# A change to a kernel

A Trainium2 kernel in Tile. Each change is traced through the code before it is run; then its result is given, and at the end why.

## The reference

~~~python
import numpy as np
import jax
import jax.numpy as jnp
def _softmax(x, axis=-1):
    return jax.nn.softmax(x, axis=axis)
def _gelu(x):
    return jax.nn.gelu(x, approximate=True)
def _silu(x):
    return jax.nn.silu(x)
def _sigmoid(x):
    return jax.nn.sigmoid(x)
def _layernorm(x, axis=-1, eps=1e-05):
    m = jnp.mean(x, axis=axis, keepdims=True)
    v = jnp.var(x, axis=axis, keepdims=True)
    return (x - m) / jnp.sqrt(v + eps)
def _scatter_add(tgt, idx, src, axis=0):
    return tgt.at[idx].add(src)
def _segment_sum(src, seg, n):
    return jax.ops.segment_sum(src, seg, n)
kernel_name = 'mk_gnn_preln_d1_gnn_r8_e1dc40'
def setup_inputs(seed: int=0):
    np.random.seed(seed)
    _w = jnp.asarray
    def _rec_inputs():
        import jax
        import jax.numpy as jnp
        _gk = jax.random.key(seed)
        x = -0.000202 + 1 * jax.random.normal(jax.random.fold_in(_gk, 1), (12500, 128), jnp.float32)
        src = jax.random.randint(jax.random.fold_in(_gk, 2), (200000,), 0, 12500, jnp.int32)
        dst = jax.random.randint(jax.random.fold_in(_gk, 3), (200000,), 0, 12500, jnp.int32)
        _o = jnp.argsort(dst, stable=True)
        src = src[_o]
        dst = dst[_o]
        edge_attr_128 = -8.16379e-05 + 0.999858 * jax.random.normal(jax.random.fold_in(_gk, 12), (200000, 128), jnp.float32)
        edge_weight = jax.random.uniform(jax.random.fold_in(_gk, 13), (200000,), jnp.float32, 0.0, 0.999998)
        return (x, src, dst, edge_attr_128, edge_weight)
    x, src, dst, edge_attr_128, edge_weight = _rec_inputs()
    def _L0_gnn_setup():
        import jax, jax.numpy as jnp
        import numpy as np
        N_NODES = 6250
        N_EDGES = 100000
        D = 128
        EPS = 1e-12
        key = jax.random.key(seed)
        ks = jax.random.split(key, 12)
        s = 1.0 / np.sqrt(D)
        return {'node_features': jax.random.normal(ks[0], (N_NODES, D), jnp.float32), 'edge_features': jax.random.normal(ks[1], (N_EDGES, D), jnp.float32), 'src': jax.random.randint(ks[2], (N_EDGES,), 0, N_NODES, jnp.int32), 'dst': jax.random.randint(ks[3], (N_EDGES,), 0, N_NODES, jnp.int32), 'edge_weight_raw': jax.random.uniform(ks[4], (N_EDGES,), jnp.float32), 'W_pool': jax.random.normal(ks[5], (D, D), jnp.float32) * s, 'b_pool': jnp.zeros((D,), jnp.float32), 'W1_self': jax.random.normal(ks[6], (D, D), jnp.float32) * s, 'W1_neigh': jax.random.normal(ks[7], (D, D), jnp.float32) * s, 'b1': jnp.zeros((D,), jnp.float32), 'W2_self': jax.random.normal(ks[8], (D, D), jnp.float32) * s, 'W2_neigh': jax.random.normal(ks[9], (D, D), jnp.float32) * s, 'b2': jnp.zeros((D,), jnp.float32)}
    _L0_gnn_all = _L0_gnn_setup()
    _L0_gnn_in = {k: v for k, v in _L0_gnn_all.items() if k in ('W_pool', 'b_pool', 'W1_self', 'W1_neigh', 'b1', 'W2_self', 'W2_neigh', 'b2')}
    del _L0_gnn_all
    return {'x': x, 'src': src, 'dst': dst, 'edge_attr_128': edge_attr_128, 'edge_weight': edge_weight, 'L0_gnn_W_pool': _L0_gnn_in['W_pool'], 'L0_gnn_b_pool': _L0_gnn_in['b_pool'], 'L0_gnn_W1_self': _L0_gnn_in['W1_self'], 'L0_gnn_W1_neigh': _L0_gnn_in['W1_neigh'], 'L0_gnn_b1': _L0_gnn_in['b1'], 'L0_gnn_W2_self': _L0_gnn_in['W2_self'], 'L0_gnn_W2_neigh': _L0_gnn_in['W2_neigh'], 'L0_gnn_b2': _L0_gnn_in['b2']}
def reference(x, src, dst, edge_attr_128, edge_weight, L0_gnn_W_pool, L0_gnn_b_pool, L0_gnn_W1_self, L0_gnn_W1_neigh, L0_gnn_b1, L0_gnn_W2_self, L0_gnn_W2_neigh, L0_gnn_b2):
    import jax
    import jax.numpy as jnp
    def _L0_gnn_ref(node_features, edge_features, src, dst, edge_weight_raw, W_pool, b_pool, W1_self, W1_neigh, b1, W2_self, W2_neigh, b2):
        import jax, jax.numpy as jnp
        import numpy as np
        N_NODES = 6250
        N_EDGES = 100000
        D = 128
        EPS = 1e-12
        N = node_features.shape[0]
        deg = jax.ops.segment_sum(jnp.ones_like(edge_weight_raw), dst, num_segments=N)
        wsum = jax.ops.segment_sum(edge_weight_raw, dst, num_segments=N)
        w = edge_weight_raw / jnp.maximum(wsum, EPS)[dst]
        feat = jax.nn.relu(node_features @ W_pool + b_pool)
        msg = feat[src] * w[:, None]
        neigh = jax.ops.segment_max(msg, dst, num_segments=N)
        neigh = jnp.where(deg[:, None] > 0, neigh, 0.0)
        rst = node_features @ W1_self + neigh @ W1_neigh + b1
        nrm = jnp.linalg.norm(rst, axis=1, keepdims=True)
        rst = rst / jnp.maximum(nrm, EPS)
        h = jax.nn.relu(rst)
        msg2 = h[src] * w[:, None]
        neigh2 = jax.ops.segment_sum(msg2, dst, num_segments=N) / jnp.maximum(deg, 1.0)[:, None]
        out = jax.nn.relu(h @ W2_self + neigh2 @ W2_neigh + b2)
        return out
    h = jnp.maximum(_layernorm(x, axis=-1), 0.0)
    x = x + _L0_gnn_ref(h, edge_attr_128, src, dst, edge_weight, L0_gnn_W_pool, L0_gnn_b_pool, L0_gnn_W1_self, L0_gnn_W1_neigh, L0_gnn_b1, L0_gnn_W2_self, L0_gnn_W2_neigh, L0_gnn_b2)
    return x
_drawn_inputs = setup_inputs
def setup_inputs(seed=0):
    import zlib
    import numpy as np
    out = dict(_drawn_inputs(seed))
    spreads = {'L0_gnn_b_pool': (0.0, 0.8), 'L0_gnn_b1': (0.0, 0.8), 'L0_gnn_b2': (0.0, 0.1)}
    factors = {'edge_weight': 8.0, 'L0_gnn_W_pool': 8.0, 'L0_gnn_W1_neigh': 8.0, 'L0_gnn_W2_neigh': 8.0}
    for name, (base, spread) in spreads.items():
        noise = np.random.default_rng([zlib.crc32(name.encode()), seed]).standard_normal(out[name].shape)
        drawn = base * np.exp(spread * noise) if base else spread * noise
        out[name] = jnp.asarray(drawn.astype(out[name].dtype))
    for name, factor in factors.items():
        out[name] = (out[name] * factor).astype(out[name].dtype)
    return out
~~~

## The kernel

This version passes the check below. Parts that the changes do not touch are left out, as marked.

~~~python
from contextlib import ExitStack
import concourse.bass as bass
import concourse.tile as tile
from concourse import mybir
from concourse._compat import with_exitstack
F32 = mybir.dt.float32
BF16 = mybir.dt.bfloat16
I16 = mybir.dt.int16
I32 = mybir.dt.int32
U8 = mybir.dt.uint8
AF = mybir.ActivationFunctionType
OP = mybir.AluOpType
AX = mybir.AxisListType
PSUM = bass.MemoryType.PSUM
DRAM = bass.MemoryType.DRAM
P = 128
D = 128
G = 512
Q = 4
LW = 48
LAG = 4
NEG = -3.0e38
LN_EPS = 1e-5
TINY = 1e-12
PAST = 1 << 20
SLOW_B = 64
ROW_SHIFT = 9
BL = 8
XC = 8
FIRST = 8
@with_exitstack
def gnn_kernel(ctx, tc, x, src, dst, ew, w_pool, b_pool, w1s, w1n, b1, w2s, w2n, b2, out):
    nc = tc.nc
    N = x.shape[0]
    E = src.shape[0]
    HI = -(-N // P)
    NP = HI * P
    NF = N // P
    GF, TAIL = divmod(E, G)
    NG = GF + 1
    NT = -(-NG // P)
    RHO = N * G / E
    assert GF > FIRST and TAIL > 0 and TAIL % Q == 0 and E % SLOW_B == 0 and D == x.shape[1]
    const = ctx.enter_context(tc.tile_pool(name="const", bufs=1))
    dram = ctx.enter_context(tc.tile_pool(name="dram", bufs=1, space=DRAM))
    feat_d = dram.tile([NP, D], F32, name="feat_d")
    h_d = dram.tile([NP, D], F32, name="h_d")
    keep_d = dram.tile([NT * P, G], BF16, name="keep_d")
    s_d = dram.tile([2, NP], F32, name="s_d")
    hT = const.tile([P, HI, P], F32)
    agg = const.tile([P, NP + LW], F32)
    srcT = const.tile([P, NT, Q, P], I32)
    ewT = const.tile([P, NT, Q, P], F32)
    w2T = const.tile([P, NT, Q, P], F32)
    locT = const.tile([P, NT, Q, P], BF16)
    lastT = const.tile([P, NT, Q // 2, P], F32)
    invT = const.tile([P, NT, Q // 2, P], F32)
    bases = const.tile([1, NT * P], I32)
    unfit = const.tile([1, 1], I32)
    W = {name: const.tile([P, D], F32, name=f"w_{name}") for name in ("pool", "1s", "1n", "2s", "2n")}
    bp_all, b1_all, b2_all = (const.tile([P, D], F32, name=f"b_{i}") for i in range(3))
    ident = const.tile([P, P], F32)
    cols = const.tile([P, 2, LW], F32)
    both = ExitStack()
    rp = both.enter_context(tc.tile_pool(name="rows", bufs=1))
    gp = both.enter_context(tc.tile_pool(name="eg", bufs=FIRST))
    prep = ExitStack()
    wk = prep.enter_context(tc.tile_pool(name="n0", bufs=2))
    ps = prep.enter_context(tc.tile_pool(name="n0p", bufs=2, space=PSUM))
    prep.enter_context(tc.manual_schedule())
    def node_groups():
        for t0 in range(0, HI, Q):
            yield t0, min(Q, HI - t0)
    def rows_of(a, t0, n):
        whole = min(n, NF - t0)
        if whole > 0:
            yield slice(0, whole), P, a[t0 * P:(t0 + whole) * P, :].rearrange("(q p) d -> p q d", p=P)
        if whole < n:
            yield slice(n - 1, n), N - NF * P, a[NF * P:N, :][:, None, :]
    dr = rp.tile([P, NT, G + 2], I32)
    er = rp.tile([P, NT, G], F32)
    sr = w2T.bitcast(I32).rearrange("p t q n -> p t (q n)")
    nc.vector.memset(sr[:, NT - 1, :], 0)
    nc.vector.memset(dr[:, NT - 1, :], PAST)
    nc.vector.memset(dr[0:1, 0, 0:1], -1)
    nc.vector.memset(er[:, NT - 1, :], 0.0)
    def load_edges(eng, a, tl, lead, t):
        o, k, row = t * P * G, min(P, GF - t * P), 0
        if lead and t == 0:
            eng.dma_start(tl[0:1, 0, 1:], a[None, 0:G + 1])
            row, o, k = 1, G, k - 1
# ... lines 92 to 103 left out
    def load_x(t0, n):
        for q, p, view in rows_of(x, t0, min(n, HI - t0)):
            nc.sync.dma_start(xs[:p, t0 + q.start:t0 + q.stop, :], view)
# ... lines 107 to 115 left out
    bp_col = rp.tile([P, 1], F32)
    nc.sync.dma_start(bp_col, b_pool[:, None])
    def load_rest():
        for t in range(1, NT):
            load_edges(nc.sync, src, sr, 0, t)
            yield
        for name, w in (("1s", w1s), ("1n", w1n), ("2s", w2s), ("2n", w2n)):
            nc.sync.dma_start(W[name], w)
            yield
        for tl, b in ((b1_all, b1), (b2_all, b2)):
            nc.sync.dma_start(tl, b[None, :].to_broadcast([P, D]))
        for t in range(1, NT):
            yield
            load_edges(nc.sync, dst, dr, 1, t)
            yield
            load_edges(nc.sync, ew, er, 0, t)
    diff = wk.tile([P, P], F32, bufs=1)
# ... lines 133 to 138 left out
    need = rp.tile([P, NT], F32)
# ... lines 140 to 144 left out
    for name, at in (("up", 1), ("up_wrap", 1 - P), ("down", -1), ("down_wrap", P - 1)):
        shift[name] = rp.tile([P, P], F32, name=f"shift_{name}")
        nc.vector.tensor_scalar(shift[name], diff, float(at), None, op0=OP.is_equal)
    nc.vector.tensor_scalar(need, need, RHO, None, op0=OP.mult)
    sums = rp.tile([P, NT + 2], F32)
    counts = rp.tile([P, NT + 2], F32)
    heads = rp.tile([P, NT + 2], F32)
    bad = rp.tile([P, NT, 5], F32)
    for tl in (sums, counts, heads):
        nc.vector.memset(tl, 0.0)
    ones_r = rp.tile([P, G], BF16)
    nc.vector.memset(ones_r, 1.0)
    def work(name, n=G, dtype=F32):
        return rp.tile([P, n], dtype, name=f"r_{name}")
    def columns(get, f, n):
        pt = get()
        for j in range(n):
            nc.tensor.transpose(pt[:, j, :], f[:, j * P:(j + 1) * P], ident)
        return pt[:, :n, :]
    def carried(get, a, t, near, wrap, step):
        pe = get()[:, 0, 0:1]
        nc.tensor.matmul(pe, shift[near], a[:, t + 1:t + 2], start=True, stop=False)
        nc.tensor.matmul(pe, shift[wrap], a[:, t + 1 + step:t + 2 + step], start=False, stop=True)
        return pe
    def backwards(a):
        return bass.AP(tensor=a.tensor, offset=a.offset + G - 1, ap=[list(a.ap[0]), [-1, G]])
    def pairs(a):
        return a.rearrange("p (c two) -> p c two", two=2)
    def beside(get, f):
        pt = get().rearrange("p q n -> p (q n)")
        nc.scalar.activation(pt, f, AF.Copy)
        return pt
    def at_pairs(out, f, op):
        nc.vector.tensor_reduce(out, pairs(f), axis=AX.X, op=op)
    def edges1(get, t):
        before, cur, behind = (dr[:, t, i:i + G] for i in range(3))
        begin = work("first", 1)
        nc.vector.tensor_copy(begin, cur[:, 0:1])
        less = work("real", 1)
        nc.vector.tensor_scalar(less, begin, 1.0, None, op0=OP.subtract)
        pn = beside(get, cur)
        yield
        goes = work("goes", dtype=BF16)
        nc.vector.tensor_tensor(goes, pn, before, OP.is_equal)
        keep = work("keep", dtype=BF16)
        nc.vector.tensor_scalar(keep, goes, 1.0, -NEG, op0=OP.subtract, op1=OP.mult)
        nc.sync.dma_start(keep_d[t * P:(t + 1) * P, :], keep)
        yield
        last = work("last", dtype=BF16)
        nc.vector.tensor_tensor(last, pn, behind, OP.not_equal)
        yield
        loc = work("f1")
        nc.vector.scalar_tensor_tensor(loc, pn, less, last, op0=OP.subtract, op1=OP.mult)
        yield
        pe = get()[0:1, 0, :]
        nc.tensor.matmul(pe, begin, ident, start=True, stop=True)
        yield
        nc.vector.tensor_copy(bases[0:1, t * P:(t + 1) * P], pe)
        pt = columns(get, er[:, t, :], Q)
        yield
        nc.scalar.activation(ewT[:, t], pt, AF.Copy)
        yield
        pw = beside(get, er[:, t, :])
        yield
        nc.vector.tensor_tensor_scan(pw, goes, pw, 0.0, op0=OP.mult, op1=OP.add)
        nc.vector.tensor_copy(sums[:, t + 1:t + 2], pw[:, G - 1:G])
        yield
        pe = carried(get, sums, t, "up", "up_wrap", -1)
        yield
        first = work("first", 1)
        nc.vector.tensor_copy(first, pe)
        yield
        pw = beside(get, er[:, t, :])
        yield
        nc.vector.tensor_tensor_scan(pw, goes, pw, first, op0=OP.mult, op1=OP.add)
        yield
        nc.vector.tensor_tensor(er[:, t, :], pw, last, OP.mult)
        yield
        fw = work("f0")
        two, inv = fw[:, :G // 2], fw[:, G // 2:]
        at_pairs(two, loc, OP.max)
        yield
        at_pairs(inv, er[:, t, :], OP.add)
        pt = columns(get, two, Q // 2)
        yield
        nc.vector.tensor_scalar(inv, inv, TINY, None, op0=OP.max)
        nc.vector.reciprocal(inv[:, :G // 4], inv[:, :G // 4])
        yield
        nc.scalar.activation(lastT[:, t], pt, AF.Copy)
        yield
        nc.vector.reciprocal(inv[:, G // 4:], inv[:, G // 4:])
        pt = columns(get, inv, Q // 2)
        yield
        nc.scalar.activation(invT[:, t], pt, AF.Copy)
    def edges2(get, t):
        before, cur, behind = (dr[:, t, i:i + G] for i in range(3))
        begin = work("first", 1)
        nc.vector.tensor_copy(begin, cur[:, 0:1])
        pn = beside(get, cur)
# ... lines 244 to 251 left out
        nc.vector.tensor_scalar(loc, pn, begin, None, op0=OP.subtract)
        yield
        pt = columns(get, loc, Q)
# ... lines 255 to 281 left out
        pn = beside(get, cur)
# ... lines 283 to 303 left out
        pt = columns(get, bw, Q)
# ... lines 305 to 307 left out
        before, cur, behind = (dr[:, t, i:i + G] for i in range(3))
        begin = work("first", 1)
        nc.vector.tensor_copy(begin, cur[:, 0:1])
        pn = beside(get, cur)
# ... lines 312 to 337 left out
    def verdict(get):
        all_bad = work("first", 1)
        nc.vector.tensor_reduce(all_bad, bad, axis=AX.XY, op=OP.max)
        pu = get()[0:1, 0, 0:1]
        nc.tensor.matmul(pu, all_bad, ones_f, start=True, stop=True)
        yield
        nc.vector.tensor_copy(unfit, pu)
    ones_f = rp.tile([P, 1], F32)
    nc.vector.memset(ones_f, 1.0)
    eps = rp.tile([P, 1], F32)
    nc.vector.memset(eps, LN_EPS)
    def pq():
        return ps.tile([P, Q, P], F32, name="pq")
    def sources():
        for t in range(NT):
            f = wk.tile([P, G], F32, name="sf")
            nc.vector.tensor_copy(f, sr[:, t, :])
            pt = columns(pq, f, Q)
            yield
            nc.scalar.activation(srcT[:, t], pt, AF.Copy)
            yield
    def edges_of(g):
        ne = G if g < GF else TAIL
        return *divmod(g, P), ne, [(j, min(P, ne - j * P)) for j in range(-(-ne // P))]
    def gather(pool, table_d, g, byrow=None, only=None, gt=None):
        t, r, ne, chunks = edges_of(g)
        if gt is None:
            gt = pool.tile([P, Q, D], F32, name="gt")
        for j, k in chunks if only is None else chunks[only:only + 1]:
            if j == 0 and byrow and byrow.takes(g):
                continue
            nc.gpsimd.indirect_dma_start(
                out=gt[:k, j, :], out_offset=None, in_=table_d[:, :],
                in_offset=bass.IndirectOffsetOnAxis(ap=srcT[:k, t, j, r:r + 1], axis=0))
        return gt
    gts = {}
    raws = {}
    def raw_stats(r):
        mv = rp.tile([P, Q, 2], F32, name="raw_mv", bufs=2)
        for q in range(Q):
            st = rp.tile([P, 6], F32, name="raw_st", bufs=2)
            nc.vector.bn_stats(st, gts[r][:, q, :])
            nc.vector.bn_aggr(mv[:, q, :], st)
        rstd = rp.tile([P, Q], F32, name="raw_rstd", bufs=2)
        nc.scalar.activation(rstd, mv[:, :, 1], AF.Sqrt, bias=eps)
        raws[r] = mv, rstd
    def raw_rows(get, r):
        mv, rstd = raws.pop(r)
        nc.vector.reciprocal(rstd, rstd)
        off = rp.tile([P, Q], F32, name="raw_off", bufs=2)
        nc.vector.scalar_tensor_tensor(off, mv[:, :, 0], -1.0, rstd, op0=OP.mult, op1=OP.mult)
        pt = raws[r] = get()
        for q in range(Q):
            nc.scalar.activation(gts[r][:, q, :], gts[r][:, q, :], AF.Relu, bias=off[:, q:q + 1],
                                 scale=rstd[:, q:q + 1])
            nc.tensor.transpose(pt[:, q, :], gts[r][:, q, :], ident)
    def raw_product(get, r):
        nc.scalar.activation(gts[r], raws.pop(r), AF.Copy)
        pf = raws[r] = get()
        nc.tensor.matmul(pf.rearrange("p q n -> p (q n)"), W["pool"],
                         gts.pop(r).rearrange("p q n -> p (q n)"), start=True, stop=True)
    first_edges = edges1(pq, 0)
    source_steps = sources()
    rest = load_rest()
    groups = list(node_groups())
    offs, rstds, pts, pfs = ({} for _ in range(4))
    raw_chunks = [(r, j) for r in range(FIRST) for j in range(Q)]
    def split_bias():
        hi, mid = (wk.tile([P, D], BF16, name=f"b_{k}", bufs=1) for k in ("hi", "mid"))
        low, acc = (wk.tile([P, D], F32, name=f"b_{k}", bufs=1) for k in ("low", "acc"))
        nc.vector.tensor_copy(hi, bp_all)
        nc.vector.tensor_tensor(low, bp_all, hi, OP.subtract)
        nc.vector.tensor_copy(mid, low)
        nc.vector.tensor_tensor(low, low, mid, OP.subtract)
        nc.vector.tensor_scalar(acc, hi, ident[:, 0:1], None, op0=OP.mult)
        for k, part in ((1, mid), (2, low)):
            nc.vector.scalar_tensor_tensor(acc, part, ident[:, k:k + 1], acc, op0=OP.mult, op1=OP.add)
        rows = wk.tile([P, Q, D], BF16, name="b_rows", bufs=1)
        nc.vector.tensor_copy(rows, acc[:, None, :].to_broadcast([P, Q, D]))
        return rows
    for i in range(len(groups) + 3):
        at = [groups[i - k] if 0 <= i - k < len(groups) else None for k in range(4)]
        if at[3]:
            t0, n = at[3]
            pf = pfs.pop(i - 3)
            fr = wk.tile([P, Q, D], F32, name="fr", bufs=3)
            if i % 4 == 3:
                nc.scalar.activation(fr[:, :n, :], pf[:, :n, :], AF.Relu)
            else:
                nc.vector.tensor_scalar(fr[:, :n, :], pf[:, :n, :], 0.0, None, op0=OP.max)
            nc.sync.dma_start(feat_d[t0 * P:(t0 + n) * P, :].rearrange("(q p) d -> p q d", p=P),
                              fr[:, :n, :])
        if at[2]:
            t0, n = at[2]
            nc.scalar.activation(hT[:, t0:t0 + n, :], pts.pop(i - 2)[:, :n, :], AF.Copy)
            pf = pfs[i - 2] = ps.tile([P, Q, D], F32, name="pf")
# ... lines 434 to 436 left out
        if at[1]:
# ... lines 438 to 440 left out
            off = wk.tile([P, Q], F32, name="off")
            nc.vector.tensor_tensor(off, offs.pop(i - 1), rstd, OP.mult)
            xn = wk.tile([P, Q, D], F32, name="xn")
            pt = pts[i - 1] = ps.tile([P, Q, P], F32, name="pt")
# ... lines 445 to 449 left out
        if at[0]:
            t0, n = at[0]
            mv = wk.tile([P, Q, 2], F32, name="mv")
            if n < Q:
                nc.vector.memset(mv, 1.0)
            for q in range(n):
                st = wk.tile([P, 6], F32, name="st")
                nc.vector.bn_stats(st, xs[:, t0 + q, :])
                nc.vector.bn_aggr(mv[:, q, :], st)
            rstd = rstds[i] = wk.tile([P, Q], F32, name="rstd")
            nc.scalar.activation(rstd, mv[:, :, 1], AF.Sqrt, bias=eps)
            offs[i] = ps.tile([P, Q], F32, name="neg")
            nc.vector.tensor_scalar(offs[i], mv[:, :, 0], -1.0, None, op0=OP.mult)
        if 2 <= i < 22:
            next(first_edges, None)
# ... lines 465 to 468 left out
        if i < 2 or i >= len(groups) - 4:
            next(source_steps, None)
        if i >= 2:
            n = 2 if i < len(groups) else len(raw_chunks)
            for r, j in raw_chunks[:n]:
                gts[r] = gather(gp, x, r, only=j, gt=gts.get(r))
            raw_chunks = raw_chunks[n:]
        k = i - len(groups)
        if k == 1:
            raw_rows(pq, 0)
        if k == 2:
            nc.scalar.activation(gts[0], raws.pop(0), AF.Copy)
            pf = pq()
            nc.tensor.matmul(pf.rearrange("p q n -> p (q n)"), W["pool"],
                             gts[0].rearrange("p q n -> p (q n)"), start=True, stop=True)
            nc.scalar.activation(gts[0], pf, AF.Relu, bias=bp_col)
        if k in (0, 1):
            raw_stats(k)
    for steps in (first_edges, rest, source_steps):
        for _ in steps:
            pass
    prep.close()
    def background():
        for t in range(1, NT):
            yield P * t - 4, edges1, t
        for t in range(NT):
            yield NG, edges2, t
        for t in reversed(range(NT)):
            yield NG, edges3, t
        for t in range(NT):
            yield NG, fitness, t
        yield NG, lambda get, t: verdict(get), 0
    def pairs_of(g):
        t, r, ne, _ = edges_of(g)
        return t, r, ne, [(j, min(P, ne // 2 - j * P)) for j in range(-(-ne // (2 * P)))]
    class Rows:
        def __init__(self, pool, table_d, every, share, first, end):
# ... lines 506 to 509 left out
            self.ri = pool.tile([64, P], I32, name="ri", bufs=1)
# ... lines 511 to 522 left out
        def takes(self, g):
            return g % self.every == 0 and self.first <= g < self.end
        def turn(self, i):
            for g, lead, step in ((i + self.every + 2, -1, self.shift), (i + self.every + 3, -2, self.load)):
                if i == lead:
                    step(self.first)
                elif i >= 0 and self.takes(g) and not (self.early and g == self.first):
                    step(g)
        def load(self, g):
            r = g // self.every % 2 * 32
            self.index[g] = self.ri[r:r + 1, :]
            nc.sync.dma_start(self.index[g], src[None, g * G:g * G + P])
        def shift(self, g):
            nc.vector.tensor_scalar(self.index[g], self.index[g], ROW_SHIFT, None, op0=OP.logical_shift_left)
        def rows(self, i, engine):
            for g, eng, r, rb in self.plan.get(i, ()):
                if eng is not engine:
                    continue
                if g not in self.tiles:
                    self.tiles[g] = self.pool.tile([P, D], F32, name="ga", bufs=2)
                ga, ri = self.tiles[g].bitcast(U8), self.index[g]
                _, at = nc.values_load_multi_w_load_instructions(
                    ri[0:1, r:r + rb], [eng.engine], min_val=0, max_val=(N - 1) << ROW_SHIFT,
                    skip_runtime_bounds_check_because="sources of edges are nodes, as the gathers have it")
                for k in range(rb):
                    eng.dma_start(ga[r + k:r + k + 1, :], self.bytes[None, bass.ds(at[k], 4 * D)])
        def tile(self, g):
            return self.tiles.pop(g)
    def turns(behind):
        out = {}
        g = i = 0
        for n in range(HI):
            while g < NG - 1 and (g + 1 - LAG) * RHO < (n + 1) * P:
                g += 1
            i = max(i + 1, g + behind)
            out[i] = n
        return out
    held = {}
    def window_at(engine, g):
        if g % BL == 0:
            _, held[engine] = nc.values_load_multi_w_load_instructions(
                bases[0:1, g:min(g + BL, NG)], [engine], min_val=0, max_val=N - 1,
                skip_runtime_bounds_check_because="destinations of edges are nodes, as the gathers have it")
        return held[engine][g % BL]
    own = {}
    def linear(ps, t, nT, self_w, neigh_w):
        po = own.pop(t, None)
        if po is None:
            po = ps.tile([P, D], F32, name="pn")
            linear_own(po, t, self_w)
        nc.tensor.matmul(po, nT, W[neigh_w], start=False, stop=True)
        return po
    def linear_own(po, t, self_w):
        nc.tensor.matmul(po, hT[:, t, :], W[self_w], start=True, stop=False)
    def nodes1(wk, ps, t, nT, store=True):
        po = linear(ps, t, nT, "1s", "1n")
        yield
        r = wk.tile([P, D], F32)
        nc.vector.tensor_tensor(r, po, b1_all, OP.add)
        yield
        sq = wk.tile([P, D], F32)
        ss = wk.tile([P, 1], F32)
# ... lines 585 to 589 left out
        h = wk.tile([P, D], F32)
# ... lines 591 to 596 left out
        ph = ps.tile([P, P], F32, name="pn")
# ... lines 598 to 600 left out
    def x_rows(wk, t, bufs):
        (q, p, view), = rows_of(x, t, 1)
        xr = wk.tile([P, D], F32, name="xr", bufs=bufs)
        nc.sync.dma_start(xr[:p, :], view[:, 0, :])
        return xr
    def nodes2(wk, ps, t, nT, xr):
        po = linear(ps, t, nT, "2s", "2n")
        yield
        (q, p, view), = rows_of(out, t, 1)
        o = wk.tile([P, D], F32)
        nc.vector.tensor_tensor(o[:p, :], po[:p, :], b2_all[:p, :], OP.add)
        nc.vector.scalar_tensor_tensor(o[:p, :], o[:p, :], 0.0, xr[:p, :], op0=OP.max, op1=OP.add)
        nc.sync.dma_start(view[:, 0, :], o[:p, :])
    def stages(steps):
        for _ in steps:
            pass
    with tc.manual_schedule(), tc.tile_pool(name="ew", bufs=3) as wk, \
            tc.tile_pool(name="ep", bufs=2, space=PSUM) as ps:
        jobs = [(due, job(lambda: ps.tile([P, Q, P], F32, name="pq", bufs=1), t)) for due, job, t in background()]
        def side_step():
            while jobs:
                due, steps = jobs[0]
                if next(steps, jobs) is jobs:
                    jobs.pop(0)
                elif i < due:
                    break
        kts, pms, scs, sels, prs, rws, pas = ({} for _ in range(7))
        turn = turns(6)
        busy = {}
        def keep_rows(g):
            n = min(2, NG - g)
            kt = wk.tile([P, 2, G], BF16, name="kt")
            rows = keep_d[g:g + n, :]
            nc.sync.dma_start(kt[:, :n, :], bass.AP(tensor=rows.tensor, offset=rows.offset,
                                                    ap=[[0, P], [G, n], [1, G]]))
            for k in range(n):
                kts[g + k] = kt[:, k, :]
        def begin_node():
            if i in turn:
                n = turn[i]
                st = nodes1(wk, ps, n, agg[:, n * P:(n + 1) * P])
                next(st)
                busy[i + 1, 1] = st
        def window_copy(g):
            if 0 <= g < NG:
                at = window_at(mybir.EngineType.Activation, g)
                nc.scalar.activation(agg[:, bass.ds(at, LW)], pas.pop(g), AF.Copy)
        def node_stage(k):
            if (i, k) in busy:
                st = busy.pop((i, k))
                next(st, None)
                if k < 5:
                    busy[i + 1, k + 1] = st
        def weight_rows(g):
            ws[g] = wk.tile([P, Q, D], F32, name="gs", bufs=2)
            nc.sync.dma_start(ws[g].rearrange("p q n -> p (q n)"), ew[None, g * G:(g + 1) * G].to_broadcast([P, G]))
        def pq():
            return ps.tile([P, Q, P], F32, name="pq", bufs=1)
        ws = {}
        weight_rows(0)
        keep_rows(0)
        keep_rows(2)
        carry = NEG
        byrow = Rows(wk, feat_d, 12, [(nc.sync, 96, 8), (nc.scalar, 32, 4)], 24, NG - 16)
        for i in range(max(turn) + 6):
            if i >= NG:
                window_copy(i - 5)
            byrow.turn(i)
            byrow.rows(i, nc.sync)
            node_stage(5)
            if i % 2 and i + 3 < NG:
                keep_rows(i + 3)
            if FIRST <= i < NG:
                gts[i] = gather(gp, feat_d, i, byrow)
            if i < FIRST:
                pm = pms[i] = ps.tile([P, G], F32, name="pm")
                w = ws.pop(i).rearrange("p q n -> p (q n)")
                if i == 0:
                    nc.vector.tensor_tensor(pm, gts.pop(0).rearrange("p q n -> p (q n)"), w, OP.mult)
                else:
                    nc.scalar.activation(pm, raws.pop(i).rearrange("p q n -> p (q n)"), AF.Relu, bias=bp_col)
                    nc.vector.tensor_tensor(pm, pm, w, OP.mult)
                if i + 1 < FIRST:
                    weight_rows(i + 1)
                    raw_rows(pq, i + 1)
            elif i < NG:
                t, r, ne, chunks = edges_of(i)
                gs = wk.tile([P, Q, D], F32, name="gs", bufs=2)
                pms[i] = ps.tile([P, G], F32, name="pm")
                gt = gts.pop(i)
                for j, k in chunks:
                    rows_j = byrow.tile(i) if j == 0 and byrow.takes(i) else gt[:k, j, :]
                    nc.scalar.activation(gs[:k, j, :], rows_j, AF.Copy, scale=ewT[:k, t, j, r:r + 1])
                    nc.tensor.transpose(pms[i][:, j * P:j * P + k], gs[:k, j, :], ident[:k, :k])
            if NG - 2 <= i < NG:
                window_copy(i - 5)
            g = i - 1
            if 0 <= g < NG:
                ne = edges_of(g)[2]
                kt, pm = kts.pop(g), pms.pop(g)
                nc.vector.tensor_tensor_scan(pm[:, :ne], kt[:, :ne], pm[:, :ne], carry,
                                             op0=OP.add, op1=OP.max)
                if g + 1 < NG:
                    carry = wk.tile([P, 1], F32, name="carry")
                    nc.vector.tensor_copy(carry, pm[:, ne - 1:ne])
                sc = scs[g] = wk.tile([P, G // 2], F32, name="sc")
                two = pm[:, :ne].rearrange("p (c two) -> p c two", two=2)
                new = kt[:, :ne].bitcast(I16).rearrange("p (c two) -> p c two", two=2)
                nc.vector.tensor_copy(sc[:, :ne // 2], two[:, :, 1])
                nc.vector.copy_predicated(sc[:, :ne // 2], new[:, :, 1], two[:, :, 0])
            node_stage(1)
            node_stage(3)
            g = i - 3
            if 0 <= g < NG:
                t, r, ne, chunks = pairs_of(g)
                sels[g] = wk.tile([P, Q // 2, LW], F32, name="sel")
                for j, k in chunks:
                    nc.vector.tensor_scalar(
                        sels[g][:k, j, :], cols[:k, 1, :], lastT[:k, t, j, r:r + 1],
                        invT[:k, t, j, r:r + 1], op0=OP.is_equal, op1=OP.mult)
                rws[g] = wk.tile([P, Q // 2, D], F32, name="rows")
                pr = prs.pop(g)
# ... lines 723 to 728 left out
            if 0 <= g < NG:
                prs[g] = ps.tile([P, Q // 2, D], F32, name="pr")
# ... lines 731 to 736 left out
            if 0 <= g < NG:
                chunks = pairs_of(g)[3]
                if g >= NG - 5 and g % 2 and not jobs:
                    pas[g] = ps.tile([P, Q, P], F32, name="pq", bufs=1)[:, 0, :LW]
                else:
                    pas[g] = ps.tile([P, LW], F32, name="pa", bufs=1)
                rows, sel = rws.pop(g), sels.pop(g)
                for j, k in chunks:
                    nc.tensor.matmul(pas[g], rows[:k, j, :], sel[:k, j, :], start=j == 0,
                                     stop=j == len(chunks) - 1)
            if i >= NG - 2:
                begin_node()
            n = HI - 2 + i - NG
            if n in (HI - 2, HI - 1) and turn.get(i + 5) == n:
                own[n] = ps.tile([P, G], F32, name="pm")[:, :D]
                linear_own(own[n], n, "1s")
            node_stage(2)
            if i + 1 < FIRST:
                raw_product(pq, i + 1)
            if i + 2 < FIRST:
                raw_stats(i + 2)
            byrow.rows(i, nc.scalar)
            if i >= FIRST and i % 3:
                side_step()
        assert not busy
        i = NG
        side_step()
    with tc.manual_schedule(), tc.tile_pool(name="ew2", bufs=3) as wk, \
            tc.tile_pool(name="ep2", bufs=3, space=PSUM) as ps:
        iota = ps.tile([P, LW], F32, bufs=1)
        nc.vector.tensor_copy(iota, cols[:, 0, :])
        byrow = Rows(wk, h_d, 8, [(nc.sync, 64, 8), (nc.scalar, 64, 8)], 8, NG - 4)
        nc.vector.memset(agg, 0.0)
        ss, pas, xrs = ({} for _ in range(3))
        turn = turns(3)
        late = None
        for i in range(max(turn) + 2):
            byrow.turn(i)
            byrow.rows(i, nc.sync)
            byrow.rows(i, nc.scalar)
            if i < NG:
                gts[i] = gather(gp, h_d, i, byrow)
                t, r, ne, chunks = edges_of(i)
                ss[i] = wk.tile([P, Q, LW], F32, name="s")
                hit = ps.tile([P, Q, LW], F32, name="hit", bufs=1)
                nc.vector.tensor_tensor(hit, iota[:, None, :].to_broadcast([P, Q, LW]),
                                        locT[:, t, :, r:r + 1].to_broadcast([P, Q, LW]), OP.is_equal)
                nc.vector.tensor_tensor(ss[i], hit, w2T[:, t, :, r:r + 1].to_broadcast([P, Q, LW]),
                                        OP.mult)
            if i + 4 in turn:
                xrs[turn[i + 4]] = x_rows(wk, turn[i + 4], 6)
            if late is not None:
                stages(late)
                late = None
# ... lines 791 to 795 left out
            if 0 <= g < NG:
                chunks = edges_of(g)[3]
                pas[g] = ps.tile([P, LW], F32, name="pa")
                gt, s = gts.pop(g), ss.pop(g)
                for j, k in chunks:
                    rows_j = byrow.tile(g) if j == 0 and byrow.takes(g) else gt[:k, j, :]
                    nc.tensor.matmul(pas[g], rows_j, s[:k, j, :], start=j == 0,
                                     stop=j == len(chunks) - 1)
            if i == NG - 1:
                for n in (HI - 2, HI - 1):
                    own[n] = ps.tile([P, D], F32, name="pn")
# ... lines 807 to 813 left out
    def each_edge(wk, body):
        with tc.For_i(0, E, SLOW_B) as e0:
            si = wk.tile([1, SLOW_B], I32)
            di = wk.tile([1, SLOW_B], I32)
            wb = wk.tile([P, SLOW_B], F32)
            nc.sync.dma_start(si, src[None, bass.ds(e0, SLOW_B)])
            nc.sync.dma_start(di, dst[None, bass.ds(e0, SLOW_B)])
            nc.sync.dma_start(wb, ew[None, bass.ds(e0, SLOW_B)].to_broadcast([P, SLOW_B]))
            for i in range(SLOW_B):
                s = nc.vector.value_load(si[0:1, i:i + 1], min_val=0, max_val=N - 1)
                d = nc.vector.value_load(di[0:1, i:i + 1], min_val=0, max_val=N - 1)
                body(bass.ds(s, 1), bass.ds(d, 1), wb[:, i:i + 1])
    flag = nc.values_load(unfit[0:1, 0:1], min_val=0, max_val=P)
    with tc.If(flag > 0):
        with tc.tile_pool(name="gt", bufs=1) as tp, tc.tile_pool(name="gw", bufs=2) as wk, \
                tc.tile_pool(name="gp", bufs=2, space=PSUM) as ps:
# ... lines 830 to 833 left out
            def count(s, d, w):
                nc.vector.tensor_tensor(acc[:, d], acc[:, d], w, OP.add)
                nc.vector.tensor_scalar(flat[:, d], flat[:, d], 1.0, None, op0=OP.add)
            each_edge(wk, count)
            for t0, n in node_groups():
                c = slice(t0 * P, (t0 + n) * P)
                k = n * P
                s1 = wk.tile([P, Q * P], F32)
                nc.vector.tensor_scalar(s1[:, :k], acc[:, c], TINY, None, op0=OP.max)
                nc.vector.reciprocal(s1[:, :k], s1[:, :k])
                s2 = wk.tile([P, Q * P], F32)
# ... lines 845 to 851 left out
            tab = tp.tile([P, NP], F32)
            bp_col = tp.tile([P, 1], F32)
            nc.sync.dma_start(bp_col, b_pool[:, None])
            for t in range(HI):
                (q, p, view), = rows_of(x, t, 1)
                xr = wk.tile([P, D], F32, name="gx")
                nc.vector.memset(xr, 0.0)
                nc.sync.dma_start(xr[:p, :], view[:, 0, :])
                st = wk.tile([P, 6], F32)
                mv = wk.tile([P, 2], F32)
# ... lines 862 to 867 left out
                pt = ps.tile([P, P], F32)
                nc.tensor.transpose(pt, xr, ident)
                nc.scalar.activation(hT[:, t, :], pt, AF.Relu)
            for t0, n in node_groups():
                pf = ps.tile([P, Q * P], F32)
# ... lines 873 to 876 left out
            def scaled(i, t):
                sb = wk.tile([P, P], F32)
                nc.sync.dma_start(sb, s_d[i:i + 1, t * P:(t + 1) * P].to_broadcast([P, P]))
                nT = wk.tile([P, P], F32)
                nc.vector.tensor_tensor(nT, acc[:, t * P:(t + 1) * P], sb, OP.mult)
                return nT
            def largest(s, d, w):
                nc.vector.scalar_tensor_tensor(acc[:, d], tab[:, s], w, acc[:, d],
                                               op0=OP.mult, op1=OP.max)
# ... lines 886 to 889 left out
            def add(s, d, w):
                nc.vector.scalar_tensor_tensor(acc[:, d], flat[:, s], w, acc[:, d],
                                               op0=OP.mult, op1=OP.add)
# ... lines 893 to 895 left out
_INS = ["x", "src", "dst", "edge_weight", "L0_gnn_W_pool", "L0_gnn_b_pool", "L0_gnn_W1_self",
        "L0_gnn_W1_neigh", "L0_gnn_b1", "L0_gnn_W2_self", "L0_gnn_W2_neigh", "L0_gnn_b2"]
def build(inputs):
# ... lines 899 to 902 left out
    for name in _INS:
        a = np.ascontiguousarray(inputs[name])
        arrays[f"in_{name}"] = a
        args.append(nc.dram_tensor(f"in_{name}", a.shape, mybir.dt.from_np(a.dtype),
                                   kind="ExternalInput").ap())
    args.append(nc.dram_tensor("out", inputs["x"].shape, F32, kind="ExternalOutput").ap())
# ... lines 909 to 911 left out
def kernel(**inputs):
    from concourse.bass_utils import run_bass_kernel_spmd
    nc, arrays = build(inputs)
    return run_bass_kernel_spmd(nc, [arrays], core_ids=[0]).results[0]["out"]
~~~

## The check

Each version is built for the chip and then run in the instruction-level simulator with its race detector on. The run must end, and the outputs must be finite and agree with the reference within bounds. A version can fail by a data race, a semaphore race, a deadlock, NaN or inf, wrong values, a read of memory that it has not written, or a refusal by the build. The simulator fills memory that was never written with NaN and refuses most reads of bytes that still belong to an earlier tile. Tile gives a tile its slot at its first write; tiles of one tag take their slots in the order in which the code first writes them, while other ready work may be reordered; a deadlock over slots is found when the kernel is built.

## Change 1, to the kernel above

~~~diff
--- before.py
+++ after.py
@@ -27,7 +27,10 @@
 ROW_SHIFT = 9
 BL = 8
 XC = 8
-FIRST = 8
+FIRST = 14
+RING = 8
+WIDE = 2 * RING
+LESS = 80
 @with_exitstack
 def gnn_kernel(ctx, tc, x, src, dst, ew, w_pool, b_pool, w1s, w1n, b1, w2s, w2n, b2, out):
     nc = tc.nc
@@ -40,7 +43,7 @@
     NG = GF + 1
     NT = -(-NG // P)
     RHO = N * G / E
-    assert GF > FIRST and TAIL > 0 and TAIL % Q == 0 and E % SLOW_B == 0 and D == x.shape[1]
+    assert GF > LESS and NT == 4 and TAIL > 0 and TAIL % Q == 0 and E % SLOW_B == 0 and D == x.shape[1]
     const = ctx.enter_context(tc.tile_pool(name="const", bufs=1))
     dram = ctx.enter_context(tc.tile_pool(name="dram", bufs=1, space=DRAM))
     feat_d = dram.tile([NP, D], F32, name="feat_d")
@@ -63,7 +66,7 @@
     cols = const.tile([P, 2, LW], F32)
     both = ExitStack()
     rp = both.enter_context(tc.tile_pool(name="rows", bufs=1))
-    gp = both.enter_context(tc.tile_pool(name="eg", bufs=FIRST))
+    gp = both.enter_context(tc.tile_pool(name="eg", bufs=1))
     prep = ExitStack()
     wk = prep.enter_context(tc.tile_pool(name="n0", bufs=2))
     ps = prep.enter_context(tc.tile_pool(name="n0p", bufs=2, space=PSUM))
@@ -77,6 +80,14 @@
             yield slice(0, whole), P, a[t0 * P:(t0 + whole) * P, :].rearrange("(q p) d -> p q d", p=P)
         if whole < n:
             yield slice(n - 1, n), N - NF * P, a[NF * P:N, :][:, None, :]
+    ring = [gp.tile([P, Q, D], F32, name=f"gt{k}") for k in range(RING)]
+    lent = locT.bitcast(F32)
+    ring += [lent[:, t:t + 2].rearrange("p t q n -> p (t q n)").rearrange("p (q d) -> p q d", d=D) for t in (0, 2)]
+    ring += [a[:, 2:4].rearrange("p t q n -> p (t q) n") for a in (lastT, invT)]
+    ring += [w2T[:, t] for t in range(NT)]
+    assert len(ring) == WIDE and LESS % WIDE == 0
+    def buffer(g, wide):
+        return ring[g % (WIDE if wide and g < LESS else RING)]
     dr = rp.tile([P, NT, G + 2], I32)
     er = rp.tile([P, NT, G], F32)
     sr = w2T.bitcast(I32).rearrange("p t q n -> p t (q n)")
@@ -359,10 +370,8 @@
     def edges_of(g):
         ne = G if g < GF else TAIL
         return *divmod(g, P), ne, [(j, min(P, ne - j * P)) for j in range(-(-ne // P))]
-    def gather(pool, table_d, g, byrow=None, only=None, gt=None):
+    def gather(gt, table_d, g, byrow=None, only=None):
         t, r, ne, chunks = edges_of(g)
-        if gt is None:
-            gt = pool.tile([P, Q, D], F32, name="gt")
         for j, k in chunks if only is None else chunks[only:only + 1]:
             if j == 0 and byrow and byrow.takes(g):
                 continue
@@ -373,29 +382,35 @@
     gts = {}
     raws = {}
     def raw_stats(r):
-        mv = rp.tile([P, Q, 2], F32, name="raw_mv", bufs=2)
+        mv = rp.tile([P, Q, 2], F32, name="raw_mv", bufs=3)
         for q in range(Q):
             st = rp.tile([P, 6], F32, name="raw_st", bufs=2)
             nc.vector.bn_stats(st, gts[r][:, q, :])
             nc.vector.bn_aggr(mv[:, q, :], st)
-        rstd = rp.tile([P, Q], F32, name="raw_rstd", bufs=2)
+        rstd = rp.tile([P, Q], F32, name="raw_rstd", bufs=3)
         nc.scalar.activation(rstd, mv[:, :, 1], AF.Sqrt, bias=eps)
         raws[r] = mv, rstd
-    def raw_rows(get, r):
-        mv, rstd = raws.pop(r)
+    def raw_scale(r):
+        mv, rstd = raws[r]
         nc.vector.reciprocal(rstd, rstd)
-        off = rp.tile([P, Q], F32, name="raw_off", bufs=2)
+        off = rp.tile([P, Q], F32, name="raw_off", bufs=3)
         nc.vector.scalar_tensor_tensor(off, mv[:, :, 0], -1.0, rstd, op0=OP.mult, op1=OP.mult)
-        pt = raws[r] = get()
+        raws[r] = off, rstd
+    def raw_norm(r):
+        off, rstd = raws.pop(r)
         for q in range(Q):
             nc.scalar.activation(gts[r][:, q, :], gts[r][:, q, :], AF.Relu, bias=off[:, q:q + 1],
                                  scale=rstd[:, q:q + 1])
+    def raw_columns(get, r):
+        pt = raws[r] = get()
+        for q in range(Q):
             nc.tensor.transpose(pt[:, q, :], gts[r][:, q, :], ident)
+    def raw_back(r):
+        nc.scalar.activation(gts[r], raws.pop(r), AF.Copy)
     def raw_product(get, r):
-        nc.scalar.activation(gts[r], raws.pop(r), AF.Copy)
         pf = raws[r] = get()
         nc.tensor.matmul(pf.rearrange("p q n -> p (q n)"), W["pool"],
-                         gts.pop(r).rearrange("p q n -> p (q n)"), start=True, stop=True)
+                         gts[r].rearrange("p q n -> p (q n)"), start=True, stop=True)
     first_edges = edges1(pq, 0)
     source_steps = sources()
     rest = load_rest()
@@ -415,6 +430,17 @@
         rows = wk.tile([P, Q, D], BF16, name="b_rows", bufs=1)
         nc.vector.tensor_copy(rows, acc[:, None, :].to_broadcast([P, Q, D]))
         return rows
+    ws, kts = {}, {}
+    def weight_rows(g, w):
+        ws[g] = w
+        nc.sync.dma_start(w, ew[None, g * G:(g + 1) * G].to_broadcast([P, G]))
+    def keep_rows(g, kt):
+        n = min(2, NG - g)
+        rows = keep_d[g:g + n, :]
+        nc.sync.dma_start(kt[:, :n, :], bass.AP(tensor=rows.tensor, offset=rows.offset,
+                                                ap=[[0, P], [G, n], [1, G]]))
+        for k in range(n):
+            kts[g + k] = kt[:, k, :]
     for i in range(len(groups) + 3):
         at = [groups[i - k] if 0 <= i - k < len(groups) else None for k in range(4)]
         if at[3]:
@@ -466,23 +492,30 @@
             next(rest, None)
         if i == 1:
             bias_rows = split_bias()
-        if i < 2 or i >= len(groups) - 4:
+        if i < 2 or 9 <= i < 15:
             next(source_steps, None)
         if i >= 2:
-            n = 2 if i < len(groups) else len(raw_chunks)
+            n = 2 + (i % 4 == 2) if i < len(groups) else len(raw_chunks)
             for r, j in raw_chunks[:n]:
-                gts[r] = gather(gp, x, r, only=j, gt=gts.get(r))
+                gts[r] = gather(buffer(r, True), x, r, only=j)
             raw_chunks = raw_chunks[n:]
+        if i == len(groups) - 1:
+            w_first, kt_first = (rp.tile([P, G], F32, name=f"r_f{k}") for k in range(2))
+            kt_first = kt_first.bitcast(BF16).rearrange("p (two n) -> p two n", two=2)
+            weight_rows(0, w_first)
+            keep_rows(0, kt_first)
         k = i - len(groups)
         if k == 1:
-            raw_rows(pq, 0)
+            raw_scale(0)
+            raw_norm(0)
+            raw_columns(pq, 0)
         if k == 2:
-            nc.scalar.activation(gts[0], raws.pop(0), AF.Copy)
-            pf = pq()
-            nc.tensor.matmul(pf.rearrange("p q n -> p (q n)"), W["pool"],
-                             gts[0].rearrange("p q n -> p (q n)"), start=True, stop=True)
-            nc.scalar.activation(gts[0], pf, AF.Relu, bias=bp_col)
-        if k in (0, 1):
+            raw_back(0)
+            raw_product(pq, 0)
+            nc.scalar.activation(gts[0], raws.pop(0), AF.Relu, bias=bp_col)
+            raw_scale(1)
+            raw_norm(1)
+        if 0 <= k < 3:
             raw_stats(k)
     for steps in (first_edges, rest, source_steps):
         for _ in steps:
@@ -624,17 +657,11 @@
                     jobs.pop(0)
                 elif i < due:
                     break
-        kts, pms, scs, sels, prs, rws, pas = ({} for _ in range(7))
+        pms, scs, sels, prs, rws, pas = ({} for _ in range(6))
         turn = turns(6)
         busy = {}
-        def keep_rows(g):
-            n = min(2, NG - g)
-            kt = wk.tile([P, 2, G], BF16, name="kt")
-            rows = keep_d[g:g + n, :]
-            nc.sync.dma_start(kt[:, :n, :], bass.AP(tensor=rows.tensor, offset=rows.offset,
-                                                    ap=[[0, P], [G, n], [1, G]]))
-            for k in range(n):
-                kts[g + k] = kt[:, k, :]
+        def keep_tile():
+            return wk.tile([P, 2, G], BF16, name="kt")
         def begin_node():
             if i in turn:
                 n = turn[i]
@@ -651,15 +678,11 @@
                 next(st, None)
                 if k < 5:
                     busy[i + 1, k + 1] = st
-        def weight_rows(g):
-            ws[g] = wk.tile([P, Q, D], F32, name="gs", bufs=2)
-            nc.sync.dma_start(ws[g].rearrange("p q n -> p (q n)"), ew[None, g * G:(g + 1) * G].to_broadcast([P, G]))
         def pq():
             return ps.tile([P, Q, P], F32, name="pq", bufs=1)
-        ws = {}
-        weight_rows(0)
-        keep_rows(0)
-        keep_rows(2)
+        def pn():
+            return ps.tile([P, Q, P], F32, name="pn")
+        keep_rows(2, keep_tile())
         carry = NEG
         byrow = Rows(wk, feat_d, 12, [(nc.sync, 96, 8), (nc.scalar, 32, 4)], 24, NG - 16)
         for i in range(max(turn) + 6):
@@ -669,23 +692,24 @@
             byrow.rows(i, nc.sync)
             node_stage(5)
             if i % 2 and i + 3 < NG:
-                keep_rows(i + 3)
+                keep_rows(i + 3, keep_tile())
             if FIRST <= i < NG:
-                gts[i] = gather(gp, feat_d, i, byrow)
+                gts[i] = gather(buffer(i, True), feat_d, i, byrow)
             if i < FIRST:
-                pm = pms[i] = ps.tile([P, G], F32, name="pm")
-                w = ws.pop(i).rearrange("p q n -> p (q n)")
-                if i == 0:
-                    nc.vector.tensor_tensor(pm, gts.pop(0).rearrange("p q n -> p (q n)"), w, OP.mult)
-                else:
-                    nc.scalar.activation(pm, raws.pop(i).rearrange("p q n -> p (q n)"), AF.Relu, bias=bp_col)
-                    nc.vector.tensor_tensor(pm, pm, w, OP.mult)
+                pms[i] = ps.tile([P, G], F32, name="pm")
+                if i > 0:
+                    nc.scalar.activation(pms[i], raws.pop(i).rearrange("p q n -> p (q n)"), AF.Relu, bias=bp_col)
                 if i + 1 < FIRST:
-                    weight_rows(i + 1)
-                    raw_rows(pq, i + 1)
+                    weight_rows(i + 1, wk.tile([P, G], F32, name="gs", bufs=2))
+                    raw_columns(pn, i + 1)
+                if i + 2 < FIRST:
+                    raw_scale(i + 2)
+                    raw_norm(i + 2)
+                if i + 1 < FIRST:
+                    raw_back(i + 1)
             elif i < NG:
                 t, r, ne, chunks = edges_of(i)
-                gs = wk.tile([P, Q, D], F32, name="gs", bufs=2)
+                gs = wk.tile([P, G], F32, name="gs", bufs=2).rearrange("p (q d) -> p q d", d=D)
                 pms[i] = ps.tile([P, G], F32, name="pm")
                 gt = gts.pop(i)
                 for j, k in chunks:
@@ -708,6 +732,9 @@
                 new = kt[:, :ne].bitcast(I16).rearrange("p (c two) -> p c two", two=2)
                 nc.vector.tensor_copy(sc[:, :ne // 2], two[:, :, 1])
                 nc.vector.copy_predicated(sc[:, :ne // 2], new[:, :, 1], two[:, :, 0])
+            if i < FIRST:
+                rows = gts.pop(i).rearrange("p q n -> p (q n)")
+                nc.vector.tensor_tensor(pms[i], pms[i] if i else rows, ws.pop(i), OP.mult)
             node_stage(1)
             node_stage(3)
             g = i - 3
@@ -753,8 +780,8 @@
             node_stage(2)
             if i + 1 < FIRST:
                 raw_product(pq, i + 1)
-            if i + 2 < FIRST:
-                raw_stats(i + 2)
+            if i + 3 < FIRST:
+                raw_stats(i + 3)
             byrow.rows(i, nc.scalar)
             if i >= FIRST and i % 3:
                 side_step()
@@ -775,7 +802,7 @@
             byrow.rows(i, nc.sync)
             byrow.rows(i, nc.scalar)
             if i < NG:
-                gts[i] = gather(gp, h_d, i, byrow)
+                gts[i] = gather(buffer(i, False), h_d, i, byrow)
                 t, r, ne, chunks = edges_of(i)
                 ss[i] = wk.tile([P, Q, LW], F32, name="s")
                 hit = ps.tile([P, Q, LW], F32, name="hit", bufs=1)
~~~

### Trace

**Step 1. Hunks in order.**
- Constants: `FIRST` goes from 8 to 14; `RING = 8`, `WIDE = 16` and `LESS = 80` are new.
- The assert now demands `GF > LESS` and `NT == 4`.
- Pool `eg` has `bufs=1`. The ring is eight tiles `gt0..gt7` plus views of `locT` (two), `lastT[:, 2:4]`, `invT[:, 2:4]` and `w2T[:, 0..3]`.
- `gather` takes its target buffer. The raw_* helpers are split, and `raw_mv`, `raw_rstd` and `raw_off` get three slots.
- `weight_rows` and `keep_rows` move up. In prep, the source steps, gather rate and first loads change; `w_first` and `kt_first` use names `r_f0` and `r_f1`.
- First pass: gathers use `buffer(i, True)`, raw columns go to PSUM tag `pn`, and the weight multiply moves after the scan.
- Second pass: `buffer(i, False)`.

**Step 2. Sizes.** E = 200000 gives GF = 390, TAIL = 320, NG = 391, NT = 4. N = 12500 gives HI = 98 and 25 node groups; RHO = 32. The assert holds. `lent` is [P,4,4,64] fp32, so two t-rows make 512 values. `lastT[:, 2:4]` is [P,2,2,128], seen as [P,4,128]. Each `w2T[:, t]` is [P,4,128]. The ring has 8+2+2+4 = 16 entries, as asserted.

**Step 3. `sr` lies in `w2T`; do raw gathers overwrite it early?** Ring entries 12 and 13 are `w2T[:, 0]` and `w2T[:, 1]`, used by r = 12 and 13. Sources take two steps for t = 0 at i = 0, 1 and six steps for t = 1..3 at i = 9..14. Raw chunks go two or three per turn from i = 2: r = 12 begins at chunk 48, reached near i = 22. By then every `sr` read has been issued, and Tile tracks the write after read on the same tensor. The condition on `next(rest, None)` is left out, so whether `sr[:, 1..3]` is loaded before i = 9 is not visible.

**Step 4. `r_f0` and `r_f1` are also the names of `work("f0")` and `work("f1")`.** `first_edges` is stepped at i = 2..21, which is 20 steps, enough to finish `edges1(0)`. `w_first` and `kt_first` come at i = 24. The next user is `edges1(1)`, whose `loc` is its fourth step, at i = 19 of the first pass. `w_first` is last read at i = 0 and `kt_first` by the `copy_predicated` at i = 2. The slots are free by then. `keep_d` rows 0 and 1 were stored by the second step of `edges1(0)`, so the first keep rows have a writer.

**Step 5. Raw pipeline, first trips.** Prep k = 2 leaves `raws[1]` as `off, rstd` consumed by `raw_norm(1)`, and `raw_stats(2)` done. At i = 0: `raw_columns(pn, 1)`, `raw_scale(2)`, `raw_norm(2)`, `raw_back(1)`, then `raw_product(pq, 1)` and `raw_stats(3)`. At i = 1 the activation pops `raws[1]` into `pms[1]`. At i = 13 only the multiply remains, with `ws[13]` loaded at i = 12. Three slots cover the live statistics. PSUM tags stay pm 2, pr 2, pn 2, pq 1, pa 1, which is eight banks if the left-out lines add none. Node work first starts at turn i = 13, when raw columns no longer ask for `pn`. `pms[i]` is multiplied at trip i and scanned at trip i+1, and `pms[0]` is first written by that multiply from `gts[0]`. No fault appears.

**Step 6. Who else writes the lent views while g < 80?** `edges1` writes `lastT[:, t]` and `invT[:, t]` for t = 1, 2, 3 from `background()`. Its due values 124, 252 and 380 might suggest late writes. But `side_step` runs
`if next(steps, jobs) is jobs: jobs.pop(0)` / `elif i < due: break`,
so it always takes one step before looking at `due`. Jobs therefore run far ahead of their due values.

**Step 7. Date those writes.** `edges1` has 19 yields, hence 20 segments: segment 18 holds `nc.scalar.activation(lastT[:, t], pt, AF.Copy)` and segment 20 holds the `invT` copy. `side_step` runs when `i >= FIRST and i % 3`: i = 14, 16, 17, 19, 20, and so on. Call 2m falls at i = 13 + 3m and call 2m+1 at 14 + 3m. Job t = 1 uses calls 1 to 20. Call 20 exhausts it, pops it and goes on to the first segment of t = 2. So segment s of t = 2 is call 19 + s.
- `lastT[:, 2]` is written in call 37, at i = 68.
- `invT[:, 2]` is written in call 39, at i = 71.

For t = 3, segment 18 is call 56, at i = 97, after LESS.

**Step 8. Date the last gathers into the views.** `buffer(g, True)` gives `ring[g % 16]` for g < 80. Entry 10 (`lastT[:, 2:4]`) is used by g = 10, 26, 42, 58 and 74. Entry 11 (`invT[:, 2:4]`) is used by g = 11, 27, 43, 59 and 75. At i = 74, `gather(buffer(74, True), feat_d, 74, byrow)` writes all four chunks; 74 is not a multiple of 12, so `byrow` skips none. Chunks j = 0 and 1 are `lastT[:, 2, 0]` and `lastT[:, 2, 1]`, finished six trips before. At i = 75 the same happens to `invT[:, 2]`, finished four trips before. Tile orders these overlapping writes on the same tensors, so the feature rows land after the columns and the columns are lost.

**Step 9. Does anything restore them?** `edges1(2)` runs once. The printed parts of `edges2` build `loc` and its columns and do not write `lastT`; the rest is left out. The first pass reads `lastT[:k, t, j, r:r + 1]` with t = 2 for g = 256..383, comparing it with `cols[:k, 1, :]`. Those operands are now gathered ReLU features, finite and nonnegative, and essentially never equal to a local column number. `sel` is then almost all zeros, so the windows copied into `agg` hold zeros where the segment maxima belong, or a stray scale from `invT`. All bytes were written and finite, so no NaN and no unwritten read arises.

**Step 10. Remaining views.** `edges2(0)` starts with call 58, at i = 100; entries 8, 9 and 12..15 are last gathered by g = 79. Those views are clear of this hazard. The second pass uses only entries 0..7, so the columns it needs survive.

**Step 11. Weighing.** The overwrite of `lastT[:, 2]` and `invT[:, 2]` follows from printed loop counts and holds on every schedule. About a third of the edge groups lose their max aggregation, with `W1_neigh` scaled by 8, so the deviation is large. The escape would be the unfit flag selecting the slow path, whose `fitness` is left out; nothing printed sets it for this reason. The forecast is finite wrong values.

Verdict before the run: it gives wrong values (chance of passing: 5 in 100).

### Result

The version gave wrong values.

~~~text
output 0 (12500, 128): relative error 2.775e-02 (under 2e-2 is asked for); farthest at (9875, 73): 1.8880094289779663 for 2.2559409141540527
~~~

## Trying a fix

Steps 7 and 8 found it: `LESS = 80` lets g = 74 and 75 gather over t = 2's finished columns. Row 9875 lies near group 308, within 256..383, so 1.888 against 2.256 fits. A repair must end lending before turn 68; 64 is the largest multiple of `WIDE` that does.

~~~diff
--- before.py
+++ after.py
@@ -31,5 +31,5 @@
 RING = 8
 WIDE = 2 * RING
-LESS = 80
+LESS = 64
 @with_exitstack
 def gnn_kernel(ctx, tc, x, src, dst, ew, w_pool, b_pool, w1s, w1n, b1, w2s, w2n, b2, out):
~~~

Views 10 and 11 are now last gathered into at turns 58 and 59, before the column writes at turns 68 and 71; the other views end by 63, before `edges2`. The asserts hold, and group 64 starts at ring entry 0, last used by group 48. No space is added and the side steps keep their turns. The residual risk is a second value fault hidden under the first, or a conflict in left-out lines. Chance of passing: 93 in 100.

The patched version passed the check.

The run confirms that the patched version passes; it was not run on a chip. The patch cures the fault and gives up the eight lent buffers for groups 64 to 79 only. The cause's "must end lending before turn 68" is too strict: only the two views that hold t = 2's columns bind, `invT` until turn 71, and holding back `edges1` for t = 2 past turn 75 is another place to mend.

## Why change 1 failed

A slice lent as scratch has to be past its last scratch write and read before its real contents are written, unless the lending begins only after the last read of those contents. The date of the real write comes from `side_step`, which takes at least one step per call whatever `due` says; the date of the scratch write comes from `g < LESS` in `buffer`. Before the change the gathers had their own `gt` tiles, so neither date mattered.

A chip would be harmed likewise (not run): Tile's dependency tracking keeps this program order, and the order itself is wrong.

The trace in hindsight. The forecast of finite wrong values was right, and steps 6 to 8 decided it; the patched version, which changes only `LESS`, bears them out.

Step 11 is false in "so the deviation is large": the reported relative error is only a little over the bound.

Step 9's "essentially never equal to a local column number" rests on the left-out filling of `cols`; exact ReLU zeros are common, and they miss only if the columns start at 1, as `less` suggests. Step 5 is false in "At i = 13 only the multiply remains": trip 13 still runs the Relu activation of `raws.pop(13)` into `pms[13]` before it, which does not touch the verdict. The result settles step 11's doubt about the slow path: the output was still wrong, so nothing rescued it.

To carry over. When a change lends tables as scratch until a fixed trip, compute the trip at which each lent slice gets its real contents from the job stepping, not from the due values, and compare it with the last scratch write and read of that slice; lending that begins after the last read of the real contents is safe too.
